# A change to a kernel

A Trainium2 kernel in raw Bass for eight cores. Each change is traced through the code before it is run; then its result is given, and at the end why.

## The inputs

From the reference program:

~~~python
kernel_name = 'mk_seq_preln_d1_jaxref_2048_e87a02'
def setup_inputs(seed: int = 0):
    np.random.seed(seed)
    _w = jnp.asarray
    def _L0_attn_setup():
        import jax, jax.numpy as jnp
        import numpy as np
        H, DH, DR = (16, 128, 64)
        DN = DH - DR
        EPS = 1e-06
        def rmsnorm(x, w):
            return x * jax.lax.rsqrt(jnp.mean(x * x, axis=-1, keepdims=True) + EPS) * w
        def apply_rope(x, f):
            B, S, Hh, dr = x.shape
            xp = x.reshape(B, S, Hh, dr // 2, 2)
            x0, x1 = (xp[..., 0], xp[..., 1])
            cos, sin = (f[..., 0], f[..., 1])
            r0 = x0 * cos - x1 * sin
            r1 = x0 * sin + x1 * cos
            return jnp.stack([r0, r1], axis=-1).reshape(B, S, Hh, dr)
        key = jax.random.key(seed)
        ks = jax.random.split(key, 6)
        B, S, D, DL = (2, 2048, 2048, 512)
        x = jax.random.normal(ks[0], (B, S, D), jnp.float32)
        pos = jnp.arange(S, dtype=jnp.float32)[:, None]
        inv = 1.0 / 10000.0 ** (jnp.arange(0, DR, 2, dtype=jnp.float32) / DR)
        theta = pos * inv
        freqs = jnp.stack([jnp.cos(theta), jnp.sin(theta)], axis=-1)
        sc = lambda k, sh: jax.random.normal(k, sh, jnp.float32) * 0.02
        wq_w = sc(ks[1], (H * DH, D))
        wq_b = jnp.zeros((H * DH,), jnp.float32)
        wkv_a_w = sc(ks[2], (DL, D))
        wkv_b_w = sc(ks[3], (2 * H * DH, DL))
        norm_w = jnp.ones((DL,), jnp.float32)
        out_w = sc(ks[4], (D, H * DH))
        out_b = jnp.zeros((D,), jnp.float32)
        return dict(x=x, freqs=freqs, wq_w=wq_w, wq_b=wq_b, wkv_a_w=wkv_a_w, wkv_b_w=wkv_b_w, norm_w=norm_w, out_w=out_w, out_b=out_b)
    _L0_attn_in = _L0_attn_setup()
    def _L0_ffn_setup():
        import jax, jax.numpy as jnp
        import numpy as np
        B, S, H, I = (1, 64, 2048, 6144)
        def _quantized_matmul(x, w, scale):
            wq = w.astype(jnp.float8_e4m3fn).astype(x.dtype)
            y = jnp.einsum('bsi,io->bso', x, wq)
            return y * scale
        key = jax.random.key(seed)
        ks = jax.random.split(key, 7)
        return {'x': jax.random.normal(ks[0], (B, S, H), dtype=jnp.float32), 'gate_w': jax.random.normal(ks[1], (H, I), dtype=jnp.float32) * 0.02, 'up_w': jax.random.normal(ks[2], (H, I), dtype=jnp.float32) * 0.02, 'down_w': jax.random.normal(ks[3], (I, H), dtype=jnp.float32) * 0.02, 'gate_scale': jax.random.uniform(ks[4], (I,), dtype=jnp.float32, minval=0.5, maxval=1.5), 'up_scale': jax.random.uniform(ks[5], (I,), dtype=jnp.float32, minval=0.5, maxval=1.5), 'down_scale': jax.random.uniform(ks[6], (H,), dtype=jnp.float32, minval=0.5, maxval=1.5)}
    _L0_ffn_in = _L0_ffn_setup()
    _d = {
        "L0_attn_x": _L0_attn_in["x"],
        "L0_attn_freqs": _L0_attn_in["freqs"],
        "L0_attn_wq_w": _L0_attn_in["wq_w"],
        "L0_attn_wq_b": _L0_attn_in["wq_b"],
        "L0_attn_wkv_a_w": _L0_attn_in["wkv_a_w"],
        "L0_attn_wkv_b_w": _L0_attn_in["wkv_b_w"],
        "L0_attn_norm_w": _L0_attn_in["norm_w"],
        "L0_attn_out_w": _L0_attn_in["out_w"],
        "L0_attn_out_b": _L0_attn_in["out_b"],
        "L0_ffn_gate_w": _L0_ffn_in["gate_w"],
        "L0_ffn_up_w": _L0_ffn_in["up_w"],
        "L0_ffn_down_w": _L0_ffn_in["down_w"],
        "L0_ffn_gate_scale": _L0_ffn_in["gate_scale"],
        "L0_ffn_up_scale": _L0_ffn_in["up_scale"],
        "L0_ffn_down_scale": _L0_ffn_in["down_scale"],
    }
    _x0 = _d["L0_attn_x"]
    _d["L0_attn_x"] = jax.random.normal(jax.random.fold_in(jax.random.key(seed), 1), (4, 2048, 2048), dtype=_x0.dtype)
    del _x0
    return _d
~~~

## The kernel

This version passes the check below. Parts that the changes do not touch are left out, as marked.

~~~python
import numpy as np
import ml_dtypes
import contextlib
import concourse.bass as bass
import concourse.mybir as mybir
from concourse.bass_utils import run_bass_kernel_spmd
from concourse.alu_op_type import AluOpType as Op
F32 = mybir.dt.float32
BF16 = mybir.dt.bfloat16
FP8 = mybir.dt.float8e4
I32 = mybir.dt.int32
AFT = mybir.ActivationFunctionType
AX = mybir.AxisListType
bfd = ml_dtypes.bfloat16
SS = 1.0 / float(np.sqrt(128.0))
SQRT_MAGIC = 0x1FBD1DF5
ROUND_UP = 1.0 + 2.0 ** -7
VW = 130
STEPS_0 = [
    "q16 K0:7",
    "",
    "",
# ... lines 23 to 32 left out
STEPS_V = [
# ... lines 34 to 46 left out
STEPS_N = [
# ... lines 48 to 60 left out
V_ON_ACT = (0, 1, 2)
DVE_ORDER = ("evict", "mask", "heads")
def value_on_act(g, tt):
    return tt < 8 if g == 0 else tt % 4 in V_ON_ACT
def values_taken(g, tt):
    mine = value_on_act(g, tt)
    return sum(1 for k in range(16 * g + tt + 1) if value_on_act(k // 16, k % 16) == mine)
NORM_ON_ACT = (8, 9, 10, 12, 13, 14, 15)
# ... lines 69 to 71 left out
    def put(s, job, b, lo, n):
        steps[s].append((job, b, lo, n))
        if lo + n == UNITS[job[0]]:
            ends[s].append(job)
    n = h + 1
    at = 0
# ... lines 78 to 96 left out
        for s, d, lo, n in ([(s, 0, 2 * s, 2) for s in range(6)] + [(s, 1, 3 * s - 18, 3) for s in range(6, 10)]
                            + [(10, 0, 12, 3), (11, 1, 12, 3)]):
            put(s, ("P", 0, d), 7 - d, lo, n)
    return steps, ends
def first_plan():
    q, k, v = (lambda i: ("Q", 0, i)), (lambda i: ("K", 0, i)), (lambda i: ("V", 0, i))
    return [(q(0), 2), (k(0), 3), (v(0), 2), (v(1), 3), (v(2), 2), (v(3), 3), (k(1), 2), (v(4), 3), (v(5), 2),
            (v(6), 3), (v(7), 2), (q(1), 3), (k(2), 6), (v(8), 7), (v(9), 2), (v(10), 6), (v(11), 7), (k(3), 2),
            (v(12), 4), (v(13), 6), (("N", 0), 7), (v(14), 4), (("X", 0), 6), (v(15), 5), (("Y", 0), 7)]
CUT = 384
UNITS = {"Q": 16, "K": 4, "V": 4, "N": 3, "X": 1, "Y": 1, "P": 16}
KIND_COUNT = {
# ... lines 109 to 117 left out
def count(job):
    return KIND_COUNT[job[0]](*job[1:])
def build_nc():
    nc = bass.Bass("TRN2", target_bir_lowering=False)
    def din(name, shape, dt=F32):
        return nc.dram_tensor(name, shape, dt, kind="ExternalInput")
# ... lines 124 to 138 left out
    out_d = nc.dram_tensor("out", [1024, 2048], F32, kind="ExternalOutput")
    res_d = nc.dram_tensor("res_scr", [1024, 2048], F32, kind="Internal")
    es = contextlib.ExitStack()
    sem = lambda n: es.enter_context(nc.semaphore(n))
    A = bass.AP
    place = [16512]
    def at(name, cols, dt, offset):
        return nc.alloc_sbuf_tensor_at(name, [128, cols], dt, offset=offset)
    def take(nbytes):
        place[0] += nbytes
        return place[0] - nbytes
# ... lines 150 to 155 left out
    o_kb = take(8192)
    o_wq = take(12288)
    o_wk = take(2048)
    o_wv = take(8192)
# ... lines 160 to 162 left out
    o_p = take(8192)
    o_qb = take(4096)
    o_bc = take(8192)
    o_cf = take(1024)
    o_cb = take(1024)
    o_small = take(2816)
    XQT = at("XQT", 16384, BF16, o_xqt)
    OT = at("OT", 16384, BF16, o_ot)
    LATT = at("LATT", 8192, BF16, o_latt)
    VB = [at("VBa", 8320, BF16, o_vb0), at("VBb", 8320, BF16, o_vb1)]
    KB = [at("KBa", 2048, BF16, o_kb), at("KBb", 2048, BF16, o_kb + 4096)]
    QB = [at("QBa", 1024, BF16, o_qb), at("QBb", 1024, BF16, o_qb + 2048)]
    WQ = [at(f"WQ{i}", 2048, BF16, o_wq + 4096 * i) for i in range(3)]
    WK = [at(f"WK{i}", 512, BF16, o_wk + 1024 * i) for i in range(2)]
    WV = [at(f"WV{i}", 2048, BF16, o_wv + 4096 * i) for i in range(2)]
    KSQ = at("KSQ", 2048, BF16, o_ksq)
    QSQ = at("QSQ", 1024, BF16, o_qsq)
    ON = [at("ONa", 512, BF16, o_on), at("ONb", 512, BF16, o_on + 1024)]
    P = [at(f"P{i}", 1024, BF16, o_p + 2048 * i) for i in range(4)]
    X = [at(f"X{i}", 2048, F32, o_ot + 8192 * i) for i in range(4)]
    XOT = [at("XOTa", 4096, BF16, o_wq + 4096), at("XOTb", 4096, BF16, o_vb0 + 8320)]
    XOTL = at("XOTL", 8192, BF16, o_vb1)
    WKVA = [at(f"WKVA{i}", 2048, BF16, o_wolo + 4096 * i) for i in range(4)]
    WST = [at(f"WST{i}", 2048, F32, (o_vb0, o_vb1)[i // 2] + 8192 * (i % 2)) for i in range(4)]
    LATU = [at("LATUa", 2048, F32, o_wolo + 16384), at("LATUb", 2048, F32, o_bc)]
    LSQ = at("LSQ", 2048, BF16, o_wolo + 24576)
    DIAG = at("DIAG", 512, F32, o_wolo + 28672)
    XH = [at(f"XH{i}", 2048, BF16, o_ksq + 4096 * i) for i in range(4)]
    WO = ([at(f"WO{i}", 2048, BF16, o_wolo + 4096 * i) for i in range(8)]
          + [at(f"WO{8 + i}", 2048, BF16, o_vb0 + 4096 * i) for i in range(4)]
          + [at(f"WO{12 + i}", 2048, BF16, (o_wv, o_wv + 4096, o_wq + 4096, o_wq + 8192)[i]) for i in range(4)])
    RES = [at("RES0", 2048, F32, o_latt), at("RES1", 2048, F32, o_latt + 8192), at("RES2", 2048, F32, o_kb),
           at("RES3", 2048, F32, o_ksq)]
    XH2 = [at("XHa", 2048, BF16, o_p), at("XHb", 2048, BF16, o_p + 4096)]
    X2T = at("X2T", 16384, BF16, o_xqt)
    W8 = [at(f"W8{i}", 4096, FP8, (o_vb1, o_vb1 + 4096, o_p, o_p + 4096)[i]) for i in range(4)]
    WS = [at("WSa", 4096, BF16, o_vb1 + 8192), at("WSb", 4096, BF16, o_ksq)]
    T1 = at("T1", 4096, BF16, o_wq)
    T2 = at("T2", 4096, BF16, o_wq + 8192)
    T4 = at("T4", 4096, BF16, o_kb)
    M1C = [at("M1Ca", 512, F32, o_wv + 2048), at("M1Cb", 512, F32, o_bc + 6144)]
    U2 = at("U2", 512, F32, o_wv + 4096)
    U3 = at("U3", 512, F32, o_wv + 6144)
    CG = [at(f"CG{i}", 512, F32, o_bc + 2048 * i) for i in range(3)]
    FUSE = at("FUSE", 49152, BF16, o_ot)
    SIL = [at(f"SIL{i}", 512, BF16, o_qb + 1024 * i) for i in range(4)]
    WDF = [at(f"WDF{i}", 4096, FP8, (o_vb1, o_vb1 + 4096, o_p, o_vb1 + 8192, o_vb1 + 12288, o_p + 4096)[i])
           for i in range(6)]
    WD = [at("WDa", 24576, FP8, o_kb), at("WDb", 24576, FP8, o_xqt)]
    RB = [at(f"RB{i}", 512, F32, o_ksq + 2048 * i) for i in range(4)]
    OB = [at(f"OB{i}", 512, F32, o_wv + 2048 + 2048 * i) for i in range(3)]
    OUTB = at("OUTB", 2048, F32, o_bc)
    DSC = at("DSC", 2048, F32, o_bc)
    CF = at("CF", 256, F32, o_cf)
    CB = at("CB", 512, BF16, o_cb)
    IDF, WQB, NORMW, GSC, USC = CF[:, 0:128], CF[:, 128:144], CF[:, 144:148], CF[:, 148:196], CF[:, 196:244]
    IDB, ONES, MASK = CB[:, 0:128], CB[:, 128:256], A(CB, 256, [[512, 128], [128, 2], [1, 128]])
    so = [o_small]
    def small(name, cols, dt=F32):
        so[0] += 32 * (-(-cols * 4 // 32))
        return at(name, cols, dt, so[0] - 32 * (-(-cols * 4 // 32)))
    C2s = small("C2s", 16)
    M2s = small("M2s", 128)
    C2Q = small("C2Q", 16)
    WROPE = small("WROPE", 16)
    WQBG = small("WQBG", 16)
    EPSC = small("EPSC", 2)
    BNS = [small("BNSa", 24), small("BNSb", 24)]
    MV = small("MV", 48)
    SD = small("SD", 24)
    RSTD = small("RSTD", 24)
    VE = small("VE", 16)
    SHIFT = small("SHIFT", 16)
    MINUS = small("MINUS", 1)
    HALF = small("HALF", 1)
    NM = small("NM", 2, BF16)
    M2 = small("M2", 1)
    DG = small("DG", 2, BF16)
    ONEF = small("ONEF", 128)
    SDL = small("SDL", 16)
    RSL = small("RSL", 16)
    NBS = small("NBS", 2)
    XX = small("XX", 1)
    Y0 = small("Y0", 1)
    YR = small("YR", 1)
    YT = small("YT", 1)
    NEGB = small("NEGB", 2)
    RL = small("RL", 4)
    PS = es.enter_context(nc.psum_tensor("PS", [128, 4096], F32))
    def bank(i, lo=0, hi=512):
        return PS[:, i * 512 + lo:i * 512 + hi]
    def bankb(i):
        return PS[:, i * 512:(i + 1) * 512].bitcast(BF16)
# ... lines 256 to 262 left out
    d_heads = [sem("d_heads0"), sem("d_heads1")]
    d_turn = [sem("d_turn0"), sem("d_turn1")]
    d_wkva = [sem(f"d_wkva{i}") for i in range(4)]
    d_wq = [sem(f"d_wq{i}") for i in range(3)]
# ... lines 267 to 269 left out
    d_r = [sem(f"d_r{i}") for i in range(4)]
    d_spill = [sem(f"d_spill{i}") for i in range(4)]
    d_gu = [sem(f"d_gu{i}") for i in range(4)]
    d_dnf = [sem("d_dnf0"), sem("d_dnf1")]
# ... lines 274 to 298 left out
    v_tb = sem("v_tb")
    v_s2 = sem("v_s2")
# ... lines 301 to 306 left out
    v_fuse = sem("v_fuse")
    g_s1 = sem("g_s1")
    g_s3 = sem("g_s3")
# ... lines 310 to 342 left out
    t_m5 = sem("t_m5")
    t_m6 = sem("t_m6")
    t_m7 = sem("t_m7")
    t_d = sem("t_d")
    ENDED = {"T": t_t, "Q": t_q, "K": t_k, "N": t_n, "X": t_x, "Y": t_y, "V": t_v, "P": t_p}
    EVICTED = {"T": s_t, "Q": v_q, "K": s_k, "N": v_n, "X": v_x, "Y": v_y, "V": v_v, "P": v_add}
    PLAN = [head_plan(h) for h in range(16)]
# ... lines 350 to 354 left out
    BANK = dict(order)
    assert len(BANK) == len(order)
    BEFORE = {}
# ... lines 358 to 361 left out
    def evicted(job):
        if job[0] == "V":
            return (s_v if value_on_act(job[1], job[2]) else v_v), values_taken(job[1], job[2])
        return EVICTED[job[0]], count(job)
    def ring(job):
        return BANK[job]
    def ring_prev(job):
        return BEFORE[job]
    PLANNED = [job for job, _ in first_plan()]
    def lat_bank(tb, dl):
        return dl if tb == 0 else dl % 2
    def normalised(n):
        act = [k for k in range(n + 1) if k in NORM_ON_ACT]
        return (s_xh, len(act)) if n in NORM_ON_ACT else (v_xh, n + 1 - len(act))
    def x_count(n):
        return 16 * (n // 4 + (n % 4 > 0))
    def step(gs):
        h, s = divmod(gs, 12)
        qb, j = (0, s) if s < 4 else (1, s - 4)
        off = max(0, j - 4 * qb) * 128
        return h, s, qb, j, off
    def masked(s):
        return s < 4 or s >= 8
    def mask_count(gs):
        h, s = divmod(gs, 12)
        return 8 * h + (s + 1 if s < 4 else s - 3)
    def p_ap(gs, lo, n):
        return A(P[gs % 4], lo, [[1024, 128], [512, 2], [1, n]])
    def out_bank(t, d):
        return (7, 6, 0, 1)[d] if t == 0 else (2 + d) % 4
    def ffn_bank(u, which):
        return ((4, 5, 6, 7), (2, 3, 0, 1))[u % 2]["abcd".index(which)]
    def a_raw(u, row, half):
        lo = 2048 * row + 1024 * half
        return W8[u % 4][:, lo:lo + 1024]
    def s_sum(u, k):
        return WS[u % 2][:, 1024 * (k - 1):1024 * k]
    def fuse_at(p, row, qb):
        io = 2 * p + row
        return FUSE[:, io * 1024 + qb * 512:io * 1024 + qb * 512 + 512]
    def wd(db, c, lo, hi):
        if db == 0:
            return WDF[c // 8][:, (c % 8) * 512 + lo:(c % 8) * 512 + hi]
        return WD[(db + 1) % 2][:, c * 512 + lo:c * 512 + hi]
    def sync_prog(e):
        def load_x(n):
            if n >= 4:
                e.wait_ge(*normalised(n - 4))
            src = xq_d if n < 8 else xo_d
            e.dma_start(out=X[n % 4][:, :], in_=src.ap()[(n % 8) * 128:(n % 8 + 1) * 128, :]).then_inc(d_x[n % 4], 16)
        def turn_late(n):
            e.wait_ge(*normalised(n))
            e.dma_start_transpose(out=A(XOTL, (n - 12) * 128, [[8192, 128], [512, 16], [1, 128]]),
                                  in_=XH[n - 12][:, :]).then_inc(d_late[n - 12], 16)
        def load_wkva(dl):
            e.dma_start(out=WST[dl][:, :], in_=wkva_d.ap()[dl, :, :]).then_inc(d_wkva[dl], 16)
        for half in range(2):
            e.dma_start(out=X[0][:, half * 1024:(half + 1) * 1024],
                        in_=xq_d.ap()[0:128, half * 1024:(half + 1) * 1024]).then_inc(d_first[half], 16)
        e.dma_start(out=CB[:, :], in_=cb_d.ap()[:, :]).then_inc(d_idb, 16)
        load_x(1)
# ... lines 423 to 449 left out
        def load_res(t):
            e.dma_start(out=RES[t % 4][:, :], in_=xq_d.ap()[t * 128:(t + 1) * 128, :]).then_inc(d_r[t % 4], 16)
        def turn_heads(h, qb):
            e.wait_ge(v_on, 4 * h + 2 * qb + 2)
            e.dma_start_transpose(out=A(OT, h * 1024 + qb * 512, [[16384, 128], [128, 4], [1, 128]]),
                                  in_=ON[qb][:, :]).then_inc(d_heads[qb], 16)
# ... lines 456 to 467 left out
        for qb in range(2):
            e.wait_ge(d_heads[qb], 256)
        load_res(3)
        for t in range(8):
            e.wait_ge(v_add, 4 * (t + 1))
            e.dma_start(out=res_d.ap()[t * 128:(t + 1) * 128, :], in_=RES[t % 4][:, :]).then_inc(d_spill[t % 4], 16)
            e.wait_ge(v_xh, 16 - len(NORM_ON_ACT) + t + 1)
            e.dma_start_transpose(out=A(X2T, t * 128, [[16384, 128], [1024, 16], [1, 128]]),
                                  in_=XH2[t % 2][:, :]).then_inc(d_turn[t % 2], 16)
            if t < 4:
                e.wait_ge(d_spill[t % 4], 16)
                load_res(t + 4)
        for i in range(4):
            e.wait_ge(d_spill[i], 32)
        e.wait_ge(t_m3, 48)
        e.wait_ge(v_fuse, 96)
        e.dma_start(out=DSC[:, :], in_=A(dsc_d, 0, [[0, 128], [1, 2048]])).then_inc(d_dsc, 16)
        for m in range(32):
# ... lines 486 to 506 left out
    def gpsimd_prog(e):
        def rstd(n):
            e.wait_ge(v_var, n + 1)
            e.tensor_tensor(VE[:, n:n + 1], MV[:, 2 * n + 1:2 * n + 2], EPSC[:, 0:1], Op.add).then_inc(g_ve, 1)
            e.wait_ge(g_ve, n + 1)
            e.tensor_tensor(RSTD[:, n:n + 1], VE[:, n:n + 1], HALF[:, 0:1], Op.pow).then_inc(g_rstd, 1)
            if n in NORM_ON_ACT:
                e.tensor_tensor(SHIFT[:, n:n + 1], MV[:, 2 * n:2 * n + 1], MINUS[:, 0:1], Op.mult).then_inc(g_minus, 1)
                e.wait_ge(g_rstd, n + 1)
                e.wait_ge(g_minus, normalised(n)[1])
                e.tensor_tensor(SHIFT[:, n:n + 1], SHIFT[:, n:n + 1], RSTD[:, n:n + 1], Op.mult).then_inc(g_shift, 1)
        def first_weights(k):
            if k == 0:
                e.dma_start(out=WQ[0][:, :], in_=wq_d.ap()[0, :, :]).then_inc(d_wq[0], 16)
            elif k == 1:
                e.dma_start(out=WK[0][:, :], in_=wk_d.ap()[0, :, :]).then_inc(d_wk[0], 16)
            else:
                e.dma_start(out=WV[0][:, :], in_=wv_d.ap()[0, :, :]).then_inc(d_wv[0], 16)
        def load_wo(c0, c1):
            for c in range(c0, c1):
                e.dma_start(out=WO[c][:, :], in_=wo_d.ap()[c * 128:(c + 1) * 128, :]).then_inc(d_wo[c // 4], 16)
        def load_unit(u):
            e.dma_start(out=W8[u % 4][:, :], in_=gu_d.ap()[u, :, :]).then_inc(d_gu[u % 4], 16)
        def first_sums(u):
            e.wait_ge(d_gu[u % 4], 16 * (u // 4 + 1))
            if u >= 2:
                e.wait_ge(t_m5, u - 1)
                e.wait_ge(v_s2, u - 1)
            e.tensor_tensor(s_sum(u, 1), a_raw(u, 1, 0), a_raw(u, 1, 1), Op.add).then_inc(g_s1, 1)
            if u >= 2:
                e.wait_ge(t_m7, u - 1)
            e.tensor_tensor(s_sum(u, 3), a_raw(u, 0, 0), a_raw(u, 1, 0), Op.subtract).then_inc(g_s3, 1)
        def load_first_wd(k):
            e.dma_start(out=WDF[k][:, :], in_=dn_d.ap()[0, :, k * 4096:(k + 1) * 4096]).then_inc(d_dnf[k // 3], 16)
        def load_wd(db, k):
            e.dma_start(out=WD[(db + 1) % 2][:, k * 4096:(k + 1) * 4096],
                        in_=dn_d.ap()[db, :, k * 4096:(k + 1) * 4096]).then_inc(d_dn[(db + 1) % 2], 16)
# ... lines 544 to 573 left out
                if g >= 2:
                    e.wait_ge(t_v, count(("V", g - 2, 15)))
                e.dma_start(out=WV[g % 2][:, :], in_=wv_d.ap()[g, :, :]).then_inc(d_wv[g % 2], 16)
            if 4 <= h < 8:
                load_wo(2 * (h - 4), 2 * (h - 4) + 2)
        e.wait_ge(t_v, count(("V", 3, 15)))
        for c in range(8, 16):
            if c >= 14:
                e.wait_ge(t_q, count(("Q", c - 1, 1)))
            e.wait_ge(t_av, 144 + 3 * (c - 8))
            load_wo(c, c + 1)
        e.wait_ge(t_av, 192)
        for u in range(2):
            e.wait_ge(v_add, 8 + 4 * u)
            load_unit(u)
        first_sums(0)
        for i in range(2):
            e.wait_ge(d_turn[i], 64)
        load_unit(2)
        load_unit(3)
        e.wait_ge(d_spill[3], 32)
        first_sums(1)
        for u in range(2, 48):
            first_sums(u)
            e.wait_ge(t_m4, u - 1)
            e.wait_ge(v_s4, u - 1)
            if u < 46:
                load_unit(u + 2)
            else:
                load_first_wd(u - 46)
        e.wait_ge(t_m4, 47)
        e.wait_ge(v_s4, 47)
        load_first_wd(2)
        e.wait_ge(t_m3, 47)
        load_first_wd(3)
        load_first_wd(4)
        e.wait_ge(t_m4, 48)
        e.wait_ge(v_s4, 48)
        load_first_wd(5)
        e.wait_ge(t_m3, 48)
        for k in range(6):
            load_wd(1, k)
        for k in range(6):
            load_wd(2, k)
        e.wait_ge(t_d, 16)
        for k in range(6):
            load_wd(3, k)
        e.wait_ge(d_dn[0], 192)
        e.wait_ge(d_dn[1], 96)
    def vector_prog(e):
        nch = [0]
        def chain(ins):
            nch[0] += 1
            ins.then_inc(v_chain, 1)
            e.wait_ge(v_chain, nch[0])
        def stats(n):
            if n > 0:
                e.wait_ge(d_x[n % 4], x_count(n))
            for k in range(4):
                if n == 0 and k % 2 == 0:
                    e.wait_ge(d_first[k // 2], 16)
                ins = e.bn_stats(BNS[n % 2][:, 6 * k:6 * k + 6], X[n % 4][:, k * 512:(k + 1) * 512])
            chain(ins)
            e.bn_aggr(MV[:, 2 * n:2 * n + 2], BNS[n % 2][:, 0:24]).then_inc(v_var, 1)
        def normalise(n):
            e.wait_ge(g_rstd, n + 1)
            if n >= 4:
                e.wait_ge(t_t, count(("T", n - 4, 1)))
            e.tensor_scalar(XH[n % 4][:, :], X[n % 4][:, :], MV[:, 2 * n:2 * n + 1], RSTD[:, n:n + 1],
                            Op.subtract, Op.mult).then_inc(v_xh, 1)
        def diagonal(tb):
            r = RSL[:, 4 * tb:4 * tb + 4]
            e.wait_ge(s_rs, tb + 1)
            chain(e.reciprocal(r, SDL[:, 4 * tb:4 * tb + 4]))
            if tb > 0:
                e.wait_ge(t_bc, tb)
            for i in range(4):
                ins = e.tensor_scalar(DIAG[:, i * 128:(i + 1) * 128], IDF, RSL[:, 4 * tb + i:4 * tb + i + 1], None,
                                      Op.mult)
            ins.then_inc(v_diag, 1)
        def latent(tb):
            e.wait_ge(t_bc, tb + 1)
            for dl in range(4):
                e.wait_ge(s_lat, 4 * tb + dl + 1)
                e.tensor_mul(LATT[:, dl * 2048 + tb * 512:dl * 2048 + tb * 512 + 512],
                             LATU[tb % 2][:, dl * 512:(dl + 1) * 512], bank(5)).then_inc(v_latt, 1)
        def evict(job):
            kind = job[0]
            b = ring(job)
            if kind == "Q":
                _, h, qb = job
                e.wait_ge(t_q, count(job))
                e.tensor_scalar(QB[h % 2][:, qb * 512:(qb + 1) * 512], bank(b), WROPE[:, h:h + 1],
                                WQBG[:, h:h + 1], Op.mult, Op.add).then_inc(v_q, 1)
                if qb == 1:
                    e.wait_ge(v_q, count(job))
# ... lines 670 to 682 left out
            elif kind == "N":
                e.wait_ge(t_n, count(job))
                e.tensor_reduce(NM[:, 0:1], bank(b, 0, 16), AX.X, Op.max)
                e.tensor_reduce(NM[:, 1:2], bank(b, 16, 24), AX.X, Op.max).then_inc(v_n, 1)
            elif kind == "X":
                e.wait_ge(t_x, count(job))
                chain(e.tensor_reduce(M2[0:2, 0:1], PS[0:2, b * 512:b * 512 + 128], AX.X, Op.max))
                e.tensor_scalar(DG[0:2, 0:2], IDF[0:2, 0:2], M2[0:2, 0:1], None, Op.mult).then_inc(v_x, 1)
            elif kind == "Y":
                h = job[1]
# ... lines 693 to 701 left out
                if h >= 2:
                    e.wait_ge(s_exp, 12 * (h - 1))
                e.tensor_scalar(NEGB[:, h % 2:h % 2 + 1], YT[:, 0:1], -0.5 * SS * ROUND_UP, None, Op.mult).then_inc(v_y, 1)
        def mask(gs):
            h, s, qb, j, off = step(gs)
            if masked(s):
                e.wait_ge(s_exp, gs + 1)
                e.tensor_mul(p_ap(gs, off, 128), p_ap(gs, off, 128), MASK).then_inc(v_mask, 1)
# ... lines 710 to 723 left out
        def rope_squares():
            e.wait_ge(d_const, 48)
            e.tensor_mul(C2Q[0:64, 0:16], C2s[0:64, :], C2s[0:64, :]).then_inc(v_c2, 1)
            chain(e.memset(WROPE[0:64, 0:16], 1.0))
        def rope_weights():
            e.wait_ge(t_rope, 1)
            chain(e.tensor_copy(WROPE[64:128, 0:16], PS[64:128, 5 * 512:5 * 512 + 16]))
            chain(e.tensor_mul(WQBG[:, 0:16], WROPE[:, 0:16], WQB))
        def value_ones():
            for g in range(2):
                e.wait_ge(t_lat, 16)
                e.memset(A(VB[g], 128, [[8320, 128], [VW, 64]]), 1.0).then_inc(v_ones, 1)
# ... lines 736 to 790 left out
        def add(t, d):
            r = RES[t % 4]
            if d == 0:
                e.wait_ge(v_res, t + 1)
            e.wait_ge(t_p, 4 * t + d + 1)
            e.tensor_add(r[:, d * 512:(d + 1) * 512], bank(out_bank(t, d)), r[:, d * 512:(d + 1) * 512]).then_inc(v_add, 1)
            e.wait_ge(v_add, 4 * t + d + 1)
            ins = e.bn_stats(BNS[t % 2][:, 6 * d:6 * d + 6], r[:, d * 512:(d + 1) * 512])
            if d == 3:
                chain(ins)
                e.bn_aggr(MV[:, 32 + 2 * t:34 + 2 * t], BNS[t % 2][:, 0:24]).then_inc(v_var, 1)
        def second_sum(u):
            e.wait_ge(g_s1, u + 1)
            if u >= 2:
                e.wait_ge(t_m6, u - 1)
                e.wait_ge(v_s4, u - 1)
            e.tensor_tensor(s_sum(u, 2), s_sum(u, 1), a_raw(u, 0, 0), Op.subtract).then_inc(v_s2, 1)
        def fourth_sum(u):
            e.wait_ge(v_s2, u + 1)
            if u >= 2:
                e.wait_ge(t_m3, u - 1)
            e.tensor_tensor(s_sum(u, 4), a_raw(u, 0, 1), s_sum(u, 2), Op.subtract).then_inc(v_s4, 1)
        def t1_sum(k):
            e.tensor_tensor(A(T1, k * 128, [[4096, 128], [512, 8], [1, 128]]),
                            A(X2T, 512 + k * 128, [[16384, 128], [1024, 8], [1, 128]]),
                            A(X2T, k * 128, [[16384, 128], [1024, 8], [1, 128]]), Op.subtract).then_inc(v_tb, 1)
        def t2_sum(k):
            e.tensor_tensor(A(T2, k * 128, [[4096, 128], [512, 8], [1, 128]]),
                            A(X2T, 8 * 1024 + 512 + k * 128, [[16384, 128], [1024, 8], [1, 128]]),
                            A(T1, k * 128, [[4096, 128], [512, 8], [1, 128]]), Op.subtract).then_inc(v_tb, 1)
        def residual(t, q):
            if q == 0:
                e.wait_ge(d_outb, 16)
                e.wait_ge(d_r[t % 4], 16 * (t // 4 + 1))
            r = RES[t % 4][:, q * 512:(q + 1) * 512]
            ins = e.tensor_add(r, r, OUTB[:, q * 512:(q + 1) * 512])
            if q == 3:
                ins.then_inc(v_res, 1)
        mask(0)
        for h in range(16):
            for s in range(12):
                gs = h * 12 + s
                for part in DVE_ORDER:
                    if part == "evict":
                        for job in PLAN[h][1][s]:
                            evict(job)
                    elif part == "mask" and gs + 1 < 192:
                        mask(gs + 1)
                    elif part == "heads" and gs > 0:
                        heads_out(gs - 1)
                if h == 15 and 6 <= s < 10:
                    residual(0, s - 6)
        heads_out(191)
        for t in range(8):
            r = RES[t % 4]
            for d in range(4):
                add(t, d)
            e.wait_ge(v_var, 16 + t + 1)
            e.wait_ge(s_sd, t + 1)
            chain(e.reciprocal(RSTD[:, 16 + t:17 + t], SD[:, 16 + t:17 + t]))
            if t >= 2:
                e.wait_ge(d_turn[t % 2], 16 * (t // 2))
            e.tensor_scalar(XH2[t % 2][:, :], r[:, :], MV[:, 32 + 2 * t:33 + 2 * t], RSTD[:, 16 + t:17 + t],
                            Op.subtract, Op.mult).then_inc(v_xh, 1)
            if t < 7:
                for q in range(4):
                    residual(t + 1, q)
            if t == 5:
                second_sum(0)
                fourth_sum(0)
        for i in range(2):
            e.wait_ge(d_turn[i], 48 + 16 * (i == 0))
        for k in range(3):
            t1_sum(k)
        for k in range(3):
            e.wait_ge(v_tb, k + 1)
            t2_sum(k)
        e.wait_ge(d_turn[1], 64)
        t1_sum(3)
        e.wait_ge(v_tb, 7)
        t2_sum(3)
        b12 = A(X2T, 512, [[16384, 128], [1024, 8], [1, 512]])
        b22 = A(X2T, 8 * 1024 + 512, [[16384, 128], [1024, 8], [1, 512]])
        b21 = A(X2T, 8 * 1024, [[16384, 128], [1024, 8], [1, 512]])
        e.tensor_tensor(b12, b22, b12, Op.subtract).then_inc(v_tb, 1)
        e.wait_ge(v_tb, 8)
        e.wait_ge(d_spill[2], 32)
        e.tensor_tensor(A(T4, 0, [[4096, 128], [512, 8], [1, 512]]), b21,
                        A(T2, 0, [[4096, 128], [512, 8], [1, 512]]), Op.subtract).then_inc(v_tb, 1)
        def fuse(p, row, qb, up, n):
            e.wait_ge(s_silu, 4 * p + n)
            io = 2 * p + row
            e.scalar_tensor_tensor(fuse_at(p, row, qb), up, USC[:, io:io + 1], SIL[2 * row + qb][:, :],
                                   Op.mult, Op.mult).then_inc(v_fuse, 1)
        for u in range(48):
            p, up = divmod(u, 2)
            if u == 16:
                e.wait_ge(d_spill[0], 32)
                e.wait_ge(d_spill[1], 32)
            e.wait_ge(s_m1, u + 1)
            if u > 0:
                e.wait_ge(v_c12, u)
            e.wait_ge(t_m6, u + 1)
            e.tensor_add(U2[:, :], bank(ffn_bank(u, "b")), M1C[up][:, :]).then_inc(v_u2, 1)
            if u < 47:
                second_sum(u + 1)
            e.wait_ge(t_m7, u + 1)
            e.wait_ge(v_u2, u + 1)
            if up == 0 and p > 0:
                e.wait_ge(v_fuse, 4 * p)
            e.tensor_add(U3[:, :], bank(ffn_bank(u, "c")), U2[:, :]).then_inc(v_u3, 1)
            e.wait_ge(t_m5, u + 1)
            e.wait_ge(v_u3, u + 1)
            c22, c21, c12 = (U3, U3, U3) if up else CG
            e.tensor_add(c22[:, :], bank(ffn_bank(u, "d")), U3[:, :]).then_inc(v_c22, 1)
            if up:
                e.wait_ge(v_c22, u + 1)
                fuse(p, 1, 1, c22[:, :], 1)
                e.wait_ge(t_m2, u + 1)
                fuse(p, 0, 0, bank(ffn_bank(u, "a")), 2)
            if u < 47:
                fourth_sum(u + 1)
            e.wait_ge(t_m4, u + 1)
            if up:
                e.wait_ge(v_fuse, 4 * p + 1)
            e.tensor_add(c21[:, :], bank(ffn_bank(u, "c")), U2[:, :]).then_inc(v_c21, 1)
            if up:
                e.wait_ge(v_c21, u + 1)
                fuse(p, 1, 0, c21[:, :], 3)
            e.wait_ge(t_m3, u + 1)
            if up:
                e.wait_ge(v_fuse, 4 * p + 3)
            e.tensor_add(c12[:, :], bank(ffn_bank(u, "d")), U2[:, :]).then_inc(v_c12, 1)
            if up:
                e.wait_ge(v_c12, u + 1)
                fuse(p, 0, 1, c12[:, :], 4)
        e.wait_ge(d_dsc, 16)
        for m in range(32):
            db, t = divmod(m, 8)
            if m >= 3:
                e.wait_ge(d_ob[m % 3], 16 * (m // 3))
            for part, (b, lo, hi) in enumerate([(7, 0, CUT), (0, CUT, 512)] if m == 31 else [(4 + m % 4, 0, 512)]):
                e.wait_ge(t_d, m + 1 + part)
                chain(e.tensor_mul(OB[m % 3][:, lo:hi], bank(b, lo, hi), DSC[:, db * 512 + lo:db * 512 + hi]))
                e.wait_ge(d_rb[m % 4], 16 * (m // 4 + 1))
                e.tensor_add(OB[m % 3][:, lo:hi], OB[m % 3][:, lo:hi], RB[m % 4][:, lo:hi]).then_inc(v_out, 1)
    def scalar_prog(e):
        def sqrt_var(n):
            e.wait_ge(v_var, n + 1)
            e.activation(SD[:, n:n + 1], MV[:, 2 * n + 1:2 * n + 2], AFT.Sqrt, bias=EPSC[:, 0:1],
                         scale=1.0).then_inc(s_sd, 1)
        def transposed(n):
            if n == 8:
                e.wait_ge(s_cast, 4)
            for half in range(2):
                job = ("T", n, half)
                e.wait_ge(t_t, count(job))
                if n < 8:
                    out = A(XQT, half * 8 * 1024 + n * 128, [[16384, 128], [1024, 8], [1, 128]])
                else:
                    out = A(XOT[half], (n - 8) * 128, [[4096, 128], [512, 8], [1, 128]])
                e.activation(out, bankb(ring(job)), AFT.Identity).then_inc(s_t, 1)
        def normalise(n):
            e.wait_ge(g_shift, normalised(n)[1])
            if 4 <= n and n - 4 < 12:
                e.wait_ge(t_t, count(("T", n - 4, 1)))
            e.activation(XH[n % 4][:, :], X[n % 4][:, :], AFT.Identity, bias=SHIFT[:, n:n + 1],
                         scale=RSTD[:, n:n + 1]).then_inc(s_xh, 1)
        def lat_out(tb, dl):
            e.wait_ge(t_lat, 4 * tb + dl + 1)
            if tb > 0:
                e.wait_ge(t_ss, tb)
            e.activation(LSQ[:, dl * 512:(dl + 1) * 512], bank(lat_bank(tb, dl)), AFT.Square).then_inc(s_lsq, 1)
            if tb > 1:
                e.wait_ge(v_latt, 4 * (tb - 1))
            e.activation(LATU[tb % 2][:, dl * 512:(dl + 1) * 512], bank(lat_bank(tb, dl)), AFT.Identity,
                         scale=NORMW[:, dl:dl + 1]).then_inc(s_lat, 1)
        def cast(dl):
            e.wait_ge(d_wkva[dl], 16)
            e.activation(WKVA[dl][:, :], WST[dl][:, :], AFT.Identity).then_inc(s_cast, 1)
        def rms(tb):
            e.wait_ge(t_ss, tb + 1)
            e.activation(SDL[:, 4 * tb:4 * tb + 4], bank(4, 0, 4), AFT.Sqrt, bias=EPSC[:, 1:2],
                         scale=1.0 / 512).then_inc(s_rs, 1)
        def evict(job):
            if job[0] == "K":
                _, h, tb = job
                e.wait_ge(t_k, count(job))
                e.activation(KB[h % 2][:, tb * 512:(tb + 1) * 512], bank(ring(job)), AFT.Identity).then_inc(s_k, 1)
            elif job[0] == "V" and value_on_act(job[1], job[2]):
                _, g, tt = job
                e.wait_ge(t_v, count(job))
                e.activation(A(VB[g % 2], tt * 4 * VW, [[8320, 128], [VW, 4], [1, 128]]), bank(ring(job)),
                             AFT.Identity).then_inc(s_v, 1)
        def exps(gs):
            h, s, qb, j, off = step(gs)
            w = 512 - off
            e.wait_ge(t_s, gs + 1)
            if s == 0:
                e.wait_ge(v_y, h + 1)
            if gs >= 4:
                e.wait_ge(t_av, gs - 3)
            e.activation(p_ap(gs, off, w), A(PS, (gs % 2) * 1024 + off, [[4096, 128], [512, 2], [1, w]]), AFT.Exp,
                         bias=NEGB[:, h % 2:h % 2 + 1], scale=SS).then_inc(s_exp, 1)
# ... lines 995 to 1062 left out
        def keep_m1(u):
            e.wait_ge(t_m1, u + 1)
            if u >= 2:
                e.wait_ge(v_u2, u - 1)
            e.activation(M1C[u % 2][:, :], bank(ffn_bank(u, "a")), AFT.Identity).then_inc(s_m1, 1)
        def silu(p, row, qb, gate):
            io = 2 * p + row
            e.activation(SIL[2 * row + qb][:, :], gate, AFT.Silu, scale=GSC[:, io:io + 1]).then_inc(s_silu, 1)
        keep_m1(0)
        keep_m1(1)
        for u in range(48):
            if u >= 2:
                keep_m1(u)
            if u % 2 == 0:
                p = u // 2
                if p > 0:
                    e.wait_ge(v_fuse, 4 * p)
                e.wait_ge(v_c22, u + 1)
                silu(p, 1, 1, CG[0][:, :])
# ... lines 1082 to 1087 left out
    def tensor_prog(e):
        def ring_free(job):
            before = ring_prev(job)
            if before is not None:
                e.wait_ge(*evicted(before))
        def rope_sum():
            e.wait_ge(v_c2, 1)
            e.matmul(bank(5, 0, 16), M2s[0:64, :], C2Q[0:64, 0:16], start=True, stop=True).then_inc(t_rope, 1)
        def transposes(n, xh):
            e.wait_ge(*normalised(n))
            for half in range(2):
                job = ("T", n, half)
                ring_free(job)
                for k in range(8):
                    c = half * 8 + k
                    mm = e.matmul(bankb(ring(job))[:, k * 128:(k + 1) * 128], xh[:, c * 128:(c + 1) * 128], IDB,
                                  is_transpose=True, start=(k == 0), stop=(k == 7))
                mm.then_inc(t_t, 1)
        def xh_block(c, tb):
            if tb < 2:
                return XQT[:, c * 1024 + tb * 512:c * 1024 + tb * 512 + 512]
            if tb == 2:
                return XOT[c // 8][:, (c % 8) * 512:(c % 8 + 1) * 512]
            return XOTL[:, c * 512:(c + 1) * 512]
        def lat(tb, dl, lo=0, hi=512):
            if lo == 0:
                if tb == 0:
# ... lines 1115 to 1119 left out
            if tb < 3:
                e.wait_ge(s_t, 8 * tb + hi // 64)
            else:
                for i in range(hi // 128):
# ... lines 1124 to 1128 left out
            if hi == 512:
                mm.then_inc(t_lat, 1)
        def sumsq(tb):
            e.wait_ge(s_lsq, 4 * tb + 4)
            if tb > 0:
                e.wait_ge(s_rs, tb)
            for i in range(4):
                for dl in range(4):
                    mm = e.matmul(bank(4, i, i + 1), LSQ[:, dl * 512 + i * 128:dl * 512 + (i + 1) * 128], ONES[:, 0:1],
                                  start=(i == 0 and dl == 0), stop=(dl == 3), skip_group_check=True)
            mm.then_inc(t_ss, 1)
        def broadcast(tb):
            e.wait_ge(v_diag, tb + 1)
            if tb > 0:
                e.wait_ge(v_latt, 4 * tb)
            e.matmul(bank(5), ONEF[:, :], DIAG[:, :], start=True, stop=True).then_inc(t_bc, 1)
        def work(job, lo, n):
            kind = job[0]
# ... lines 1147 to 1203 left out
            if last:
                mm.then_inc(ENDED[kind], 1)
        def scores(gs):
            h, s, qb, j, off = step(gs)
            if s == 0:
                e.wait_ge(s_k, count(("K", h, 3)))
                e.wait_ge(v_q, count(("Q", h, 1)))
            if gs >= 2:
                e.wait_ge(s_exp, gs - 1)
            for o in range(2):
                mm = e.matmul(PS[:, (gs % 2) * 1024 + o * 512 + off:(gs % 2) * 1024 + o * 512 + 512],
                              KB[h % 2][:, o * 1024 + j * 128:o * 1024 + (j + 1) * 128],
                              QB[h % 2][:, qb * 512 + off:qb * 512 + 512], start=True, stop=True)
            mm.then_inc(t_s, 1)
        def values(gs):
            h, s, qb, j, off = step(gs)
# ... lines 1220 to 1231 left out
            for i in range(i0, 4):
# ... lines 1233 to 1235 left out
                for o in range(2):
                    mm = e.matmul(bank(4 + bk, 256 * (i % 2), 256 * (i % 2) + 129),
# ... lines 1238 to 1240 left out
                                  stop=(j == 4 * qb + i and o == 1), skip_group_check=True)
            mm.then_inc(t_av, 1)
        e.wait_ge(d_idb, 16)
        def first(i):
            job = PLANNED[i]
            if i == 0:
                e.wait_ge(s_lat, 4)
            work(job, 0, UNITS[job[0]])
# ... lines 1249 to 1265 left out
        lat(1, 1, 256, 512)
        first(0)
        transposes(8, XH[0])
        broadcast(0)
# ... lines 1270 to 1272 left out
        lat(1, 3, 256, 512)
        first(1)
        first(2)
        transposes(10, XH[2])
        sumsq(1)
        first(3)
        first(4)
        transposes(11, XH[3])
        first(5)
        broadcast(1)
        lat(2, 0)
        lat(2, 1)
        first(6)
        lat(2, 2)
        first(7)
        first(8)
        lat(2, 3)
        first(9)
        sumsq(2)
        first(10)
        lat(3, 0)
        lat(3, 1)
# ... lines 1295 to 1297 left out
        sumsq(3)
        first(11)
        first(12)
        broadcast(3)
        first(13)
        first(14)
        first(15)
        first(16)
        first(17)
        first(18)
        first(19)
        first(20)
        first(21)
        first(22)
        first(23)
        first(24)
        scores(0)
        for h in range(16):
# ... lines 1316 to 1321 left out
                if gs > 0:
                    values(gs - 1)
        values(191)
        work(("P", 0, 0), 15, 1)
        work(("P", 0, 1), 15, 1)
        for t in range(8):
            for d in range(4):
                if t == 0 and d < 2:
                    continue
                if t == 0:
                    e.wait_ge(s_exp, 191)
                elif t == 1 and d < 2:
                    e.wait_ge(s_exp, 192)
                else:
                    e.wait_ge(v_add, 4 * (t - 1) + d + 1)
                if t == 4 and d == 0:
                    e.wait_ge(d_heads[1], 256)
                for c in range(16):
                    mm = e.matmul(bank(out_bank(t, d)), OT[:, c * 1024 + t * 128:c * 1024 + (t + 1) * 128],
                                  WO[c][:, d * 512:(d + 1) * 512], start=(c == 0), stop=(c == 15))
                mm.then_inc(t_p, 1)
        def product(u, which, weights, moving, first):
            for c in range(8):
                mm = e.matmul(bank(ffn_bank(u, which)), weights[:, c * 128:(c + 1) * 128], moving(c),
                              start=(first and c == 0), stop=(c == 7), skip_group_check=True)
            return mm
        def x2(half, qb):
            return lambda c: X2T[:, (8 * half + c) * 1024 + qb * 512:(8 * half + c) * 1024 + qb * 512 + 512]
        def ts(t):
            return lambda c: t[:, c * 512:(c + 1) * 512]
        def m1(u):
            e.wait_ge(d_gu[u % 4], 16 * (u // 4 + 1))
            if u >= 2:
                e.wait_ge(v_fuse if u % 2 else s_silu, 4 * (u // 2) - 2)
            product(u, "a", a_raw(u, 0, 0), x2(0, 0), True).then_inc(t_m1, 1)
        def m2(u):
            e.wait_ge(s_m1, u + 1)
            product(u, "a", a_raw(u, 0, 1), x2(1, 0), False).then_inc(t_m2, 1)
        def m6(u):
            e.wait_ge(v_s2, u + 1)
            if u >= 2:
                e.wait_ge(v_u2, u - 1)
            product(u, "b", s_sum(u, 2), ts(T2), True).then_inc(t_m6, 1)
        def m7(u):
            e.wait_ge(g_s3, u + 1)
            if u >= 2:
                e.wait_ge(v_c21, u - 1)
            product(u, "c", s_sum(u, 3), x2(0, 1), True).then_inc(t_m7, 1)
        def m5(u):
            e.wait_ge(g_s1, u + 1)
            if u >= 2:
                e.wait_ge(v_c12, u - 1)
            product(u, "d", s_sum(u, 1), ts(T1), True).then_inc(t_m5, 1)
        def m4(u):
            e.wait_ge(v_u3, u + 1)
            product(u, "c", a_raw(u, 1, 1), ts(T4), False).then_inc(t_m4, 1)
        def m3(u):
            e.wait_ge(v_s4, u + 1)
            e.wait_ge(v_c22, u + 1)
            product(u, "d", s_sum(u, 4), x2(1, 1), False).then_inc(t_m3, 1)
        for i in range(2):
            e.wait_ge(d_turn[i], 32)
        m1(0)
        e.wait_ge(v_add, 32)
        m1(1)
        m2(0)
        m2(1)
        e.wait_ge(v_tb, 8)
        m6(0)
        e.wait_ge(v_tb, 9)
        m7(0)
        m5(0)
        e.wait_ge(v_tb, 10)
        m4(0)
        m3(0)
        m6(1)
        m7(1)
        m5(1)
        m4(1)
        m3(1)
        for u in range(2, 48):
            m1(u)
            m6(u)
            m7(u)
            m5(u)
            m2(u)
            m4(u)
            m3(u)
        def down(m, c0, c1, b, lo, hi):
            db, t = divmod(m, 8)
            for c in range(c0, c1):
                mm = e.matmul(bank(b, lo, hi), FUSE[:, c * 1024 + t * 128:c * 1024 + (t + 1) * 128], wd(db, c, lo, hi),
                              start=(c == 0), stop=(c == 47), skip_group_check=True)
            return mm
        e.wait_ge(v_fuse, 92)
        e.wait_ge(d_dnf[0], 48)
        for m in range(4):
            down(m, 0, 24, 4 + m, 0, 512)
        e.wait_ge(v_fuse, 96)
        e.wait_ge(d_dnf[1], 48)
        for m in range(4):
# ... lines 1423 to 1443 left out
_NC = [None]
def kernel(L0_attn_x, L0_attn_freqs, L0_attn_wq_w, L0_attn_wq_b, L0_attn_wkv_a_w,
# ... lines 1446 to 1451 left out
    cols = lambda v, n: f32(v).reshape(n, 128).T
    def strips(w, n, width):
        k = w.shape[1] // 128
        return con(w.reshape(n, width, k, 128).transpose(0, 3, 2, 1)).reshape(n, 128, k * width)
    wkvb = f32(L0_attn_wkv_b_w)
    pairs = lambda w: f32(w).reshape(16, 128, 24, 2, 128).transpose(2, 1, 3, 0, 4).reshape(24, 1, 128, 4096)
# ... lines 1458 to 1488 left out
def _m2_np():
    m2 = np.zeros((64, 128), dtype=np.float32)
    for i in range(32):
        for cc in range(2):
            for d in range(2):
                m2[2 * i + cc, 64 + 2 * i + d] = 1.0
    return m2
def _cb_np(h):
    i = np.arange(128)[:, None]
    j = np.arange(128)[None, :]
    cb = np.ones((128, 512), dtype=np.float32)
    cb[:, 0:128] = np.eye(128)
    cb[:, 256:384] = (i <= j)
    cb[:, 384:512] = float(h)
    return np.ascontiguousarray(cb.astype(bfd))
~~~

## The check

Each version is built for the chip and then run in the instruction-level simulator with its race detector on. The run must end, and the outputs must be finite and agree with the reference within bounds. A version can fail by a data race, a semaphore race, a deadlock, NaN or inf, wrong values, a read of memory that it has not written, or a refusal by the build. The simulator fills memory that was never written with NaN and refuses most reads of bytes that still belong to an earlier tile.

## Change 1, to the kernel above

~~~diff
--- before.py
+++ after.py
@@ -197,7 +197,7 @@
     X2T = at("X2T", 16384, BF16, o_xqt)
     W8 = [at(f"W8{i}", 4096, FP8, (o_vb1, o_vb1 + 4096, o_p, o_p + 4096)[i]) for i in range(4)]
     WS = [at("WSa", 4096, BF16, o_vb1 + 8192), at("WSb", 4096, BF16, o_ksq)]
-    T1 = at("T1", 4096, BF16, o_wq)
+    T1 = [at("T1a", 2048, BF16, o_wq), at("T1b", 2048, BF16, o_qb)]
     T2 = at("T2", 4096, BF16, o_wq + 8192)
     T4 = at("T4", 4096, BF16, o_kb)
     M1C = [at("M1Ca", 512, F32, o_wv + 2048), at("M1Cb", 512, F32, o_bc + 6144)]
@@ -205,7 +205,7 @@
     U3 = at("U3", 512, F32, o_wv + 6144)
     CG = [at(f"CG{i}", 512, F32, o_bc + 2048 * i) for i in range(3)]
     FUSE = at("FUSE", 49152, BF16, o_ot)
-    SIL = [at(f"SIL{i}", 512, BF16, o_qb + 1024 * i) for i in range(4)]
+    SIL = [at(f"SIL{i}", 512, BF16, o_wq + 4096 + 1024 * i) for i in range(4)]
     WDF = [at(f"WDF{i}", 4096, FP8, (o_vb1, o_vb1 + 4096, o_p, o_vb1 + 8192, o_vb1 + 12288, o_p + 4096)[i])
            for i in range(6)]
     WD = [at("WDa", 24576, FP8, o_kb), at("WDb", 24576, FP8, o_xqt)]
@@ -592,6 +592,7 @@
         load_unit(2)
         load_unit(3)
         e.wait_ge(d_spill[3], 32)
+        e.wait_ge(v_tb, 18)
         first_sums(1)
         for u in range(2, 48):
             first_sums(u)
@@ -810,14 +811,31 @@
             if u >= 2:
                 e.wait_ge(t_m3, u - 1)
             e.tensor_tensor(s_sum(u, 4), a_raw(u, 0, 1), s_sum(u, 2), Op.subtract).then_inc(v_s4, 1)
+        def x2_part(half, qb, c0, n, lo, width):
+            return A(X2T, (8 * half + c0) * 1024 + 512 * qb + lo, [[16384, 128], [1024, n], [1, width]])
+        def t1_part(i, lo, width):
+            return A(T1[i], lo, [[2048, 128], [512, 4], [1, width]])
+        def t_part(t, c0, n, lo, width):
+            return A(t, c0 * 512 + lo, [[4096, 128], [512, n], [1, width]])
         def t1_sum(k):
-            e.tensor_tensor(A(T1, k * 128, [[4096, 128], [512, 8], [1, 128]]),
-                            A(X2T, 512 + k * 128, [[16384, 128], [1024, 8], [1, 128]]),
-                            A(X2T, k * 128, [[16384, 128], [1024, 8], [1, 128]]), Op.subtract).then_inc(v_tb, 1)
-        def t2_sum(k):
-            e.tensor_tensor(A(T2, k * 128, [[4096, 128], [512, 8], [1, 128]]),
-                            A(X2T, 8 * 1024 + 512 + k * 128, [[16384, 128], [1024, 8], [1, 128]]),
-                            A(T1, k * 128, [[4096, 128], [512, 8], [1, 128]]), Op.subtract).then_inc(v_tb, 1)
+            for i in range(2):
+                e.tensor_tensor(t1_part(i, k * 128, 128), x2_part(0, 1, 4 * i, 4, k * 128, 128),
+                                x2_part(0, 0, 4 * i, 4, k * 128, 128), Op.subtract).then_inc(v_tb, 1)
+        def t2_sum(lo, width):
+            for i in range(2):
+                e.tensor_tensor(t_part(T2, 4 * i, 4, lo, width), x2_part(1, 1, 4 * i, 4, lo, width),
+                                t1_part(i, lo, width), Op.subtract).then_inc(v_tb, 1)
+        def t3_sum(k):
+            e.tensor_tensor(x2_part(0, 1, 0, 8, k * 128, 128), x2_part(1, 1, 0, 8, k * 128, 128),
+                            x2_part(0, 1, 0, 8, k * 128, 128), Op.subtract).then_inc(v_tb, 1)
+        def t4_sum(lo, width):
+            e.tensor_tensor(t_part(T4, 0, 8, lo, width), x2_part(1, 0, 0, 8, lo, width),
+                            t_part(T2, 0, 8, lo, width), Op.subtract).then_inc(v_tb, 1)
+        def early_sums(k):
+            e.wait_ge(d_turn[k % 2], 48 + 16 * (k // 2))
+            t1_sum(k)
+            e.wait_ge(v_tb, 3 * k + 2)
+            t3_sum(k)
         def residual(t, q):
             if q == 0:
                 e.wait_ge(d_outb, 16)
@@ -845,6 +863,12 @@
             r = RES[t % 4]
             for d in range(4):
                 add(t, d)
+                if t == 6 and d == 2:
+                    early_sums(0)
+                if t == 7 and d == 1:
+                    early_sums(1)
+                if t == 7 and d == 2:
+                    early_sums(2)
             e.wait_ge(v_var, 16 + t + 1)
             e.wait_ge(s_sd, t + 1)
             chain(e.reciprocal(RSTD[:, 16 + t:17 + t], SD[:, 16 + t:17 + t]))
@@ -858,25 +882,18 @@
             if t == 5:
                 second_sum(0)
                 fourth_sum(0)
-        for i in range(2):
-            e.wait_ge(d_turn[i], 48 + 16 * (i == 0))
-        for k in range(3):
-            t1_sum(k)
-        for k in range(3):
-            e.wait_ge(v_tb, k + 1)
-            t2_sum(k)
+        e.wait_ge(v_tb, 8)
+        t2_sum(0, 384)
+        e.wait_ge(v_tb, 11)
+        e.wait_ge(d_spill[2], 32)
+        t4_sum(0, 384)
         e.wait_ge(d_turn[1], 64)
         t1_sum(3)
-        e.wait_ge(v_tb, 7)
-        t2_sum(3)
-        b12 = A(X2T, 512, [[16384, 128], [1024, 8], [1, 512]])
-        b22 = A(X2T, 8 * 1024 + 512, [[16384, 128], [1024, 8], [1, 512]])
-        b21 = A(X2T, 8 * 1024, [[16384, 128], [1024, 8], [1, 512]])
-        e.tensor_tensor(b12, b22, b12, Op.subtract).then_inc(v_tb, 1)
-        e.wait_ge(v_tb, 8)
-        e.wait_ge(d_spill[2], 32)
-        e.tensor_tensor(A(T4, 0, [[4096, 128], [512, 8], [1, 512]]), b21,
-                        A(T2, 0, [[4096, 128], [512, 8], [1, 512]]), Op.subtract).then_inc(v_tb, 1)
+        e.wait_ge(v_tb, 14)
+        t2_sum(384, 128)
+        t3_sum(3)
+        e.wait_ge(v_tb, 16)
+        t4_sum(384, 128)
         def fuse(p, row, qb, up, n):
             e.wait_ge(s_silu, 4 * p + n)
             io = 2 * p + row
@@ -1340,15 +1357,17 @@
                     mm = e.matmul(bank(out_bank(t, d)), OT[:, c * 1024 + t * 128:c * 1024 + (t + 1) * 128],
                                   WO[c][:, d * 512:(d + 1) * 512], start=(c == 0), stop=(c == 15))
                 mm.then_inc(t_p, 1)
-        def product(u, which, weights, moving, first):
+        def product(u, which, weights, moving, first, lo=0, hi=512):
             for c in range(8):
-                mm = e.matmul(bank(ffn_bank(u, which)), weights[:, c * 128:(c + 1) * 128], moving(c),
+                mm = e.matmul(bank(ffn_bank(u, which), lo, hi), weights[:, c * 128:(c + 1) * 128], moving(c)[:, lo:hi],
                               start=(first and c == 0), stop=(c == 7), skip_group_check=True)
             return mm
         def x2(half, qb):
             return lambda c: X2T[:, (8 * half + c) * 1024 + qb * 512:(8 * half + c) * 1024 + qb * 512 + 512]
         def ts(t):
             return lambda c: t[:, c * 512:(c + 1) * 512]
+        def ts1(c):
+            return T1[c // 4][:, (c % 4) * 512:(c % 4 + 1) * 512]
         def m1(u):
             e.wait_ge(d_gu[u % 4], 16 * (u // 4 + 1))
             if u >= 2:
@@ -1371,7 +1390,7 @@
             e.wait_ge(g_s1, u + 1)
             if u >= 2:
                 e.wait_ge(v_c12, u - 1)
-            product(u, "d", s_sum(u, 1), ts(T1), True).then_inc(t_m5, 1)
+            product(u, "d", s_sum(u, 1), ts1, True).then_inc(t_m5, 1)
         def m4(u):
             e.wait_ge(v_u3, u + 1)
             product(u, "c", a_raw(u, 1, 1), ts(T4), False).then_inc(t_m4, 1)
@@ -1386,12 +1405,18 @@
         m1(1)
         m2(0)
         m2(1)
-        e.wait_ge(v_tb, 8)
-        m6(0)
-        e.wait_ge(v_tb, 9)
-        m7(0)
-        m5(0)
-        e.wait_ge(v_tb, 10)
+        e.wait_ge(v_s2, 1)
+        e.wait_ge(g_s3, 1)
+        e.wait_ge(v_tb, 11)
+        product(0, "b", s_sum(0, 2), ts(T2), True, 0, 384)
+        product(0, "c", s_sum(0, 3), x2(0, 1), True, 0, 384)
+        product(0, "d", s_sum(0, 1), ts1, True, 0, 384)
+        e.wait_ge(v_tb, 16)
+        product(0, "b", s_sum(0, 2), ts(T2), True, 384, 512).then_inc(t_m6, 1)
+        e.wait_ge(v_tb, 17)
+        product(0, "c", s_sum(0, 3), x2(0, 1), True, 384, 512).then_inc(t_m7, 1)
+        product(0, "d", s_sum(0, 1), ts1, True, 384, 512).then_inc(t_m5, 1)
+        e.wait_ge(v_tb, 18)
         m4(0)
         m3(0)
         m6(1)
~~~

### Trace

1. The diff in order.
 - `T1` becomes two buffers of 2048 bf16 (4096 bytes each): `T1a` at `o_wq`, `T1b` at `o_qb`.
 - `SIL[0..3]`, 1024 bytes each, moves from `o_qb` to `o_wq + 4096`.
 - gpsimd: `e.wait_ge(v_tb, 18)` before `first_sums(1)`.
 - vector: the sums become part helpers and `early_sums(k)`; three calls go into the t = 6 and t = 7 additions; the block after the loop is replaced.
 - tensor: `product` gains `lo, hi`; `ts1` reads the split `T1`; unit 0's m6, m7, m5 become 0:384 and 384:512 pieces with waits on `v_s2`, `g_s3` and `v_tb` 11, 16, 17, 18.

2. `v_tb` counts. `early_sums(0)`: `t1_sum` gives 1, 2, wait 2, `t3_sum` gives 3. `early_sums(1)`: 4, 5, wait 3*1+2 = 5, then 6. `early_sums(2)`: 7, 8, wait 8, then 9. Afterwards `t2_sum(0, 384)` gives 10, 11; `t4_sum` 12; `t1_sum(3)` 13, 14; `t2_sum(384, 128)` 15, 16; `t3_sum(3)` 17; last `t4_sum` 18. One engine makes every increment, and each wait names the increment of its producer, including the in-place `t3_sum` after its `t1_sum` has read.

3. Are the transposes landed? `t1_sum(k)` reads tiles k and 4+k. Tile 4 is the third on `d_turn[0]` (48), tile 5 the third on `d_turn[1]` (48), tile 6 the fourth on `d_turn[0]` (64); `48 + 16 * (k // 2)` gives 48, 48, 64. Each semaphore has one transpose in flight, since normalising tile t waits `16 * (t // 2)`. Tile 7 has its own wait of 64. Closed.

4. Can the early waits hang? At t = 6, d = 2 the vector queue waits for tile 4's transpose, whose `v_xh` was issued two tiles before. At t = 7, d = 2 it waits for tile 6, normalised at the end of t = 6. Sync needs nothing later for either. gpsimd's wait for 18 holds `first_sums(1)`, but `second_sum(1)` stands after increment 18 in the vector queue. No cycle.

5. Early writes against old owners. `T1a` covers only `WQ[0]`; WO14 starts at `o_wq + 4096`, so the projection still running at t = 7 is untouched. `T1b` covers `QB`, read by scores that precede every t ≥ 1 projection on the PE, and `t_p` has been waited. `T2` overlaps WO15 and WO12, but is written after the last `t_p` wait. `T4` overlaps `RES2`; `e.wait_ge(d_spill[2], 32)` remains. Closed.

6. Dropped `g_s1` wait in unit 0: `second_sum(0)` waits `g_s1` 1 before raising `v_s2`, so `e.wait_ge(v_s2, 1)` covers it. `e.wait_ge(v_tb, 11)` covers `T2` 0:384, `T1` and `t3_sum` 0..2; 16 and 17 cover the rest. Data is ready in each piece.

7. Do the split pieces keep accumulation right? Unit 0 uses banks 4, 5, 6, 7 for a, b, c, d. `product(0, "c", ..., True, 0, 384)` sets the bits of columns 0..383 of bank 6. Then `product(0, "c", ..., True, 384, 512)` issues `start=True` again in the same bank. By the Trainium skill's PSUM page, first_mm clears the bits of the whole 2 KiB bank on the quadrants written, not only of its columns. Bits then remain only on 384..511. `m4(0)` calls `product(..., False)` over 0..511: it overwrites 0..383 and adds on 384..511. Bank 7 meets the same with `m3(0)`.

8. Effect: `U3` and `c22` are read before m4 and m3, and the data is intact then. But `c21` in columns 0..383 loses the m7 term, and `c12` loses the m5 term. That spoils gate strips of p = 0 for 384 tokens in each half, 128 of 6144 hidden rows each. The values are finite and wrong; with 1/48 of the rows damaged, the error is probably a few percent of the output. `skip_group_check=True` means the group check does not look.

9. New place of `SIL` against later owners. From the `take` lines, `o_wq = o_kb + 8192`, so `SIL` lies at `o_kb + 12288` to `o_kb + 16384`. `WDa` is 24576 bytes at `o_kb`, so it covers all of `SIL`; the old `o_qb` was outside it. `load_wd(1, k)` writes `WD[0]`, bytes `k*4096` onward; k = 3 writes exactly 12288..16383, the four `SIL` tiles.

10. What orders that DMA after the last `SIL` reads? gpsimd waits `t_m4` 48, `v_s4` 48, then `t_m3` 48, then issues k = 0..5. No `v_fuse` wait stands in that printed tail. For u = 47 the vector queue runs `e.wait_ge(t_m3, u + 1)`, the `c12` addition, and only then `fuse(p, 0, 1, c12[:, :], 4)`, which reads `SIL[1]`. Thus the reader and the overwriting DMA both start from `t_m3` = 48.

11. Could another chain close it? `m3(47)` waits `v_c22` 48 and `v_s4` 48; `v_c22` precedes all four fuses of p = 23, and `fourth_sum(47)` is issued at u = 46. So `t_m3` 48 carries no fuse of the last pair. Sync's `v_fuse` 96 guards only `DSC`, and the PE's wait comes after `m3(47)` and does not feed gpsimd before these loads. Before the change `WDa` overlapped only `T1`, `T2`, `T4` here, all PE operands, which `t_m3` 48 does close. The read of `SIL[1]` by DVE and the write by DMA are unordered on every schedule.

12. Other `SIL` hazards: the first `silu` write follows `v_c22`, long after WO14 was read, so the start is sound. Operands are SBUF bf16 for the vector sums, legal for it.

13. Forecast: two faults are found. The lost partial sum in banks 6 and 7 would show only in the final comparison. The unordered `load_wd(1, 3)` against the last `fuse` is met during the simulated run, so a data race is expected first, with wrong values behind it.

Verdict before the run: it fails with a data race (chance of passing: 3 in 100).

### Result

The version failed with a data race.

~~~text
RaceCondition: Single-core race (core 0)
WRITE(WDa_141) without proper synchronization with prior op READ(SIL0_131) which is DVE instruction #1282, but this WRITE is only synchronized with DVE instructions through #1280. The current op is SDMA packets on SWDGE queue 0 (qPoolDynamic) engines 0,1,2,3,4,5,6,7,8,9,10,11,12,13,14,15 (#109 on engine 0).
Prior Instruction I-4103 : DVE TensorScalarPtr out=[dt.bfloat16@FUSE_130_set+47104:[[49152, 128], [1, 512]]] in=[dt.float32@PS_set+1024:[[4096, 128], [1, 512]], dt.float32@CF_152_set+242:[[256, 128], [1, 1]], dt.bfloat16@SIL0_131_set:[[512, 128], [1, 512]]] op0=AluOpType.mult reverse0=False op1=AluOpType.mult reverse1=False apply_transpose=False is_tensor_scalar_addr=False is_scalar_tensor_tensor=True is_tensor_tensor_scan=False negate_second_output=False  update:S[v_fuse]++1
Current Instruction I-1112 :  PL DMACopy out=[dt.float8e4@WDa_141_set+12288:[[24576, 128], [1, 4096]]] in=[dt.float32@dn_set+3158016:[[24576, 128], [1, 4096]]] queue=qPoolDynamic mode=Copy oob_is_err=True cce_op=AluOpType.bypass single_packet=False ant_dge_precooked=False  update:S[d_dn0]+=16
~~~

## Trying a fix

Steps 9 to 11 found it. Write `WDa`+12288 is `load_wd(1, 3)`; DVE #1282, output `FUSE`+47104 = 46*1024, is `fuse(23, 0, 0)` reading `SIL[0]`, past covered #1280. `v_fuse` 96 must precede that load. Step 7's second `start=True` in banks 6 and 7 is mended too.

~~~diff
--- before.py
+++ after.py
@@ -614,4 +614,6 @@
         e.wait_ge(t_m3, 48)
         for k in range(6):
+            if k == 3:
+                e.wait_ge(v_fuse, 96)
             load_wd(1, k)
         for k in range(6):
@@ -1415,6 +1417,6 @@
         product(0, "b", s_sum(0, 2), ts(T2), True, 384, 512).then_inc(t_m6, 1)
         e.wait_ge(v_tb, 17)
-        product(0, "c", s_sum(0, 3), x2(0, 1), True, 384, 512).then_inc(t_m7, 1)
-        product(0, "d", s_sum(0, 1), ts1, True, 384, 512).then_inc(t_m5, 1)
+        product(0, "c", s_sum(0, 3), x2(0, 1), False, 384, 512).then_inc(t_m7, 1)
+        product(0, "d", s_sum(0, 1), ts1, False, 384, 512).then_inc(t_m5, 1)
         e.wait_ge(v_tb, 18)
         m4(0)
~~~

Count 96 needs all 24 * 4 fuses, none of which needs these loads, so the wait orders every `SIL` read without a cycle. In banks 6 and 7 the first piece clears the whole bank; columns 384..511 are then overwritten by c = 0 and accumulated afterwards, and m4 and m3 add everywhere. Bank 5 receives no later sum, so its second start is harmless. The remaining risk is a later fault in the unprinted tail or a value error that the race hid. Chance of passing: 90 in 100.

The patched version passed the check.

The run reported no race, and the values agreed; the patched version was not run on a chip. The patch cures the fault and keeps the split and the early sums. Every load from `load_wd(1, 3)` onward, those into `WD[1]` included, now waits for the last fuses, though only `load_wd(1, 3)` and, later, `load_wd(3, 3)` overwrite `SIL`. The two hunks were run together, so neither was tested alone. Bank 5's second `start=True` remains, harmless because nothing accumulates there afterwards.

## Why change 1 failed

The deciding rule is in the code and the message: a wait orders only what precedes the increment it counts, and `t_m3` 48 carries the last `c22` addition but not the fuses behind it. Before the change that wait sufficed, since `T1`, `T2` and `T4` filled these bytes during the unit products and only the PE's products still read them. The Trainium skill's architecture page calls unsynchronised access to the same memory a real hazard, so a chip could multiply by weight bytes; not run.

The second fault has its own rule, from the Trainium skill's PSUM page: a start clears the written-bits of the whole bank on the quadrants written, and a later product without one adds only where a bit is set. One start in each of banks 6 and 7 therefore serves both pieces.

The trace in hindsight. Steps 9 to 11 hold, with `SIL` inside `WDa` and `t_m3` 48 carrying "no fuse of the last pair". The trace illustrated the race with the fourth fuse and `SIL[1]`; the message names the second fuse and `SIL[0]`, which step 11's argument also covers.

Step 7's repeated `start=True` in banks 6 and 7 is absent from the patched version. The failing run stopped at the race, so its wrong values were never compared, and step 8's "a few percent" was a guess. Step 12 stands on printed lines: the first `silu` call follows `e.wait_ge(v_c22, u + 1)`. Any left-out calls come after it in the same in-order queue.

To carry over. When a buffer moves to another address, list every later buffer over those bytes and check that the waits before each write to them cover the moved buffer's own last accesses, on whichever engine they run. When a PSUM product is split by columns and a later product accumulates onto it, check that no piece's start clears the bits of columns written earlier in the bank to which the later product still has to add.
